# A change to a kernel

A Trainium2 kernel in Tile. Each change is traced through the code before it is run; then its result is given, and at the end why.

## The reference

~~~python
import numpy as np
import jax
import jax.numpy as jnp
def _softmax(x, axis=-1):
    return jax.nn.softmax(x, axis=axis)
def _gelu(x):
    return jax.nn.gelu(x, approximate=True)
def _silu(x):
    return jax.nn.silu(x)
def _sigmoid(x):
    return jax.nn.sigmoid(x)
def _layernorm(x, axis=-1, eps=1e-05):
    m = jnp.mean(x, axis=axis, keepdims=True)
    v = jnp.var(x, axis=axis, keepdims=True)
    return (x - m) / jnp.sqrt(v + eps)
def _scatter_add(tgt, idx, src, axis=0):
    return tgt.at[idx].add(src)
def _segment_sum(src, seg, n):
    return jax.ops.segment_sum(src, seg, n)
kernel_name = 'mk_prb_d1_jaxref_r4_6e888b'
def setup_inputs(seed: int=0):
    np.random.seed(seed)
    _w = jnp.asarray
    def _L0_attn_setup():
        import jax, jax.numpy as jnp
        import numpy as np
        D_MODEL = 256
        N_HEADS = 16
        HEAD_DIM = D_MODEL // N_HEADS
        BATCH = 2
        SEQ = 512
        def _alibi_bias(seq_len, n_heads, dtype):
            slopes = 1.0 / 2.0 ** (jnp.arange(n_heads, dtype=dtype) / n_heads)
            rel = jnp.arange(seq_len, dtype=dtype)[None, :] - jnp.arange(seq_len, dtype=dtype)[:, None]
            return slopes[:, None, None] * rel[None, :, :]
        key = jax.random.key(seed)
        ks = jax.random.split(key, 9)
        s = 0.02
        return {'x': jax.random.normal(ks[0], (BATCH, SEQ, D_MODEL), dtype=jnp.float32), 'Wq': jax.random.normal(ks[1], (D_MODEL, D_MODEL), dtype=jnp.float32) * s, 'bq': jnp.zeros((D_MODEL,), dtype=jnp.float32), 'Wk': jax.random.normal(ks[2], (D_MODEL, D_MODEL), dtype=jnp.float32) * s, 'bk': jnp.zeros((D_MODEL,), dtype=jnp.float32), 'Wv': jax.random.normal(ks[3], (D_MODEL, D_MODEL), dtype=jnp.float32) * s, 'bv': jnp.zeros((D_MODEL,), dtype=jnp.float32), 'Wo': jax.random.normal(ks[4], (D_MODEL, D_MODEL), dtype=jnp.float32) * s, 'bo': jnpp_zeros() if False else jnp.zeros((D_MODEL,), dtype=jnp.float32)}
    _L0_attn_in = _L0_attn_setup()
    def _L0_ffn_setup():
        import jax, jax.numpy as jnp
        import numpy as np
        B, T, C = (4, 512, 256)
        E = 8
        K = 2
        H = 352
        HS = 352 * 2
        key = jax.random.key(seed)
        k = jax.random.split(key, 8)
        s = 0.02
        return {'x': jax.random.normal(k[0], (B, T, C), jnp.float32), 'Wg': jax.random.normal(k[1], (C, E), jnp.float32) * s, 'W1': jax.random.normal(k[2], (E, C, H), jnp.float32) * s, 'W2': jax.random.normal(k[3], (E, C, H), jnp.float32) * s, 'W3': jax.random.normal(k[4], (E, H, C), jnp.float32) * s, 'Ws1': jax.random.normal(k[5], (C, HS), jnp.float32) * s, 'Ws2': jax.random.normal(k[6], (C, HS), jnp.float32) * s, 'Ws3': jax.random.normal(k[7], (HS, C), jnp.float32) * s}
    _L0_ffn_in = _L0_ffn_setup()
    _d = {'L0_attn_x': _L0_attn_in['x'], 'L0_attn_Wq': _L0_attn_in['Wq'], 'L0_attn_bq': _L0_attn_in['bq'], 'L0_attn_Wk': _L0_attn_in['Wk'], 'L0_attn_bk': _L0_attn_in['bk'], 'L0_attn_Wv': _L0_attn_in['Wv'], 'L0_attn_bv': _L0_attn_in['bv'], 'L0_attn_Wo': _L0_attn_in['Wo'], 'L0_attn_bo': _L0_attn_in['bo'], 'L0_ffn_Wg': _L0_ffn_in['Wg'], 'L0_ffn_W1': _L0_ffn_in['W1'], 'L0_ffn_W2': _L0_ffn_in['W2'], 'L0_ffn_W3': _L0_ffn_in['W3'], 'L0_ffn_Ws1': _L0_ffn_in['Ws1'], 'L0_ffn_Ws2': _L0_ffn_in['Ws2'], 'L0_ffn_Ws3': _L0_ffn_in['Ws3']}
    _x0 = _d['L0_attn_x']
    _d['L0_attn_x'] = jax.random.normal(jax.random.fold_in(jax.random.key(seed), 1), (8, 1024, 256), dtype=_x0.dtype)
    del _x0
    return _d
def reference(L0_attn_x, L0_attn_Wq, L0_attn_bq, L0_attn_Wk, L0_attn_bk, L0_attn_Wv, L0_attn_bv, L0_attn_Wo, L0_attn_bo, L0_ffn_Wg, L0_ffn_W1, L0_ffn_W2, L0_ffn_W3, L0_ffn_Ws1, L0_ffn_Ws2, L0_ffn_Ws3):
    def _L0_attn_ref(x, Wq, bq, Wk, bk, Wv, bv, Wo, bo):
        import jax, jax.numpy as jnp
        import numpy as np
        D_MODEL = 256
        N_HEADS = 16
        HEAD_DIM = D_MODEL // N_HEADS
        BATCH = 2
        SEQ = 512
        def _alibi_bias(seq_len, n_heads, dtype):
            slopes = 1.0 / 2.0 ** (jnp.arange(n_heads, dtype=dtype) / n_heads)
            rel = jnp.arange(seq_len, dtype=dtype)[None, :] - jnp.arange(seq_len, dtype=dtype)[:, None]
            return slopes[:, None, None] * rel[None, :, :]
        B, S, D = x.shape
        H, Hd = (N_HEADS, HEAD_DIM)
        scale = Hd ** (-0.5)
        Q = (x @ Wq + bq).reshape(B, S, H, Hd)
        K = (x @ Wk + bk).reshape(B, S, H, Hd)
        V = (x @ Wv + bv).reshape(B, S, H, Hd)
        scores = jnp.einsum('bqhd,bkhd->bhqk', Q, K) * scale
        scores = scores + _alibi_bias(S, H, x.dtype)[None]
        attn = jax.nn.softmax(scores, axis=-1)
        out = jnp.einsum('bhqk,bkhd->bqhd', attn, V).reshape(B, S, D)
        return out @ Wo + bo
    def _L0_ffn_ref(x, Wg, W1, W2, W3, Ws1, Ws2, Ws3):
        import jax, jax.numpy as jnp
        import numpy as np
        B, T, C = (4, 512, 256)
        E = 8
        K = 2
        H = 352
        HS = 352 * 2
        b, t, c = x.shape
        xf = x.reshape(-1, c)
        n = xf.shape[0]
        router = xf @ Wg
        top_logits, idx = jax.lax.top_k(router, K)
        probs = jax.nn.softmax(top_logits.astype(jnp.float32), axis=-1).astype(x.dtype)
        w = jnp.zeros((n, E), x.dtype).at[jnp.arange(n)[:, None], idx].add(probs)
        h = jax.nn.silu(jnp.einsum('tc,ech->eth', xf, W1)) * jnp.einsum('tc,ech->eth', xf, W2)
        y = jnp.einsum('eth,ehc,te->tc', h, W3, w)
        y = y.reshape(b, t, c)
        hs = jax.nn.silu(xf @ Ws1) * (xf @ Ws2)
        y = y + (hs @ Ws3).reshape(b, t, c)
        return y
    x = L0_attn_x
    xn = _layernorm(x, axis=-1)
    x = x + _L0_attn_ref(xn, L0_attn_Wq, L0_attn_bq, L0_attn_Wk, L0_attn_bk, L0_attn_Wv, L0_attn_bv, L0_attn_Wo, L0_attn_bo) + _L0_ffn_ref(xn, L0_ffn_Wg, L0_ffn_W1, L0_ffn_W2, L0_ffn_W3, L0_ffn_Ws1, L0_ffn_Ws2, L0_ffn_Ws3)
    return x
_drawn_inputs = setup_inputs
def setup_inputs(seed=0):
    import zlib
    import numpy as np
    out = dict(_drawn_inputs(seed))
    spreads = {'L0_attn_bq': (0.0, 2.0),
     'L0_attn_bk': (0.0, 2.0),
     'L0_attn_bv': (0.0, 0.392),
     'L0_attn_bo': (0.0, 0.1)}
    factors = {'L0_attn_Wq': 8.0,
     'L0_attn_Wk': 8.0,
     'L0_ffn_Wg': 4.662,
     'L0_ffn_W1': 4.072,
     'L0_ffn_W2': 4.033,
     'L0_ffn_W3': 4.029,
     'L0_ffn_Ws1': 3.24,
     'L0_ffn_Ws2': 3.211,
     'L0_ffn_Ws3': 3.213}
    for name, (base, spread) in spreads.items():
        noise = np.random.default_rng([zlib.crc32(name.encode()), seed]).standard_normal(out[name].shape)
        drawn = base * np.exp(spread * noise) if base else spread * noise
        out[name] = jnp.asarray(drawn.astype(out[name].dtype))
    for name, factor in factors.items():
        out[name] = (out[name] * factor).astype(out[name].dtype)
    return out
~~~

## The kernel

This version passes the check below. Parts that the changes do not touch are left out, as marked.

~~~python
import heapq
from contextlib import ExitStack, nullcontext
import concourse.bass as bass
import concourse.tile as tile
from concourse import mybir
from concourse.masks import make_identity
from concourse._compat import with_exitstack
F32 = mybir.dt.float32
F32R = mybir.dt.float32r
I32 = mybir.dt.int32
U32 = mybir.dt.uint32
AF = mybir.ActivationFunctionType
ALU = mybir.AluOpType
AX = mybir.AxisListType
PSUM = bass.MemoryType.PSUM
DRAM = bass.MemoryType.DRAM
D = 256
H = 16
HD = 16
S = 1024
E = 8
HID = 352
GRP = 256
EPS = 1e-5
BLK = ((0, 128), (128, 128), (256, 96))
W1O, W2O, W3O = 0, 2 * HID, 4 * HID
PARTS = ((0, 0), (1, 0), (0, 1))
KROWS = 50
NSLOT = 4
ET = mybir.EngineType
ORDERED = {ET.PE}
# ... lines 32 to 38 stand in the diff
MXG = 620
STG = 1000
PQ = 2
LC = 4
# ... lines 43 to 48 stand in the diff
SLOW = 1
NSI = (2,6)
PJ0 = 1
PJ1 = 2
LEAD = 3
MIX = 'nnpnns'
BUFS = {"w12": 2, "oh": 3, "ln": 2}
LNW = 3 * HID
@with_exitstack
def block_kernel(ctx: ExitStack, tc, x, Wq, bq, Wk, bk, Wv, bv, Wo, bo,
                 Wg, W1, W2, W3, Ws1, Ws2, Ws3, out):
    nc = tc.nc
    NB = x.shape[0]
    NT = NB * S
    T = NT // 128
# ... lines 64 to 66 left out
    def nc_pool_dma(out, in_):
        return nc.gpsimd.dma_start(out=f32(out), in_=f32(in_))
    def dma(out, in_):
        return nc.sync.dma_start(out=f32(out), in_=f32(in_))
    if ORDERED:
        ctx.enter_context(tc.manual_schedule(engines=ORDERED))
    const = ctx.enter_context(tc.tile_pool(name="const", bufs=1))
    sb = ctx.enter_context(tc.tile_pool(name="sb", bufs=2))
    ps = ctx.enter_context(tc.tile_pool(name="ps", bufs=2, space=PSUM))
    dr = ctx.enter_context(tc.tile_pool(name="dr", bufs=1, space=DRAM))
    def gen_bank(shape, name):
        return ps.tile(shape, F32, tag="gen", bufs=3, name=name)
    w12d = dr.tile([E + 2, 128, 2 * W3O], F32R, name="w12d")
    w3d = dr.tile([E + 2, 128, 6 * D], F32R, name="w3d")
    qkd = [dr.tile([2, D, 3, S], F32R, name=f"qkd{b}") for b in range(NB)]
    vd = [dr.tile([128, 8, H, HD + 1], F32, name=f"vd{b}") for b in range(NB)]
    base = [dr.tile([128, 8, D], F32, name=f"base{b}") for b in range(NB)]
    xhd = [dr.tile([128, 8, D], F32, name=f"xhd{b}") for b in range(NB)]
# ... lines 85 to 98 stand in the diff
        return sb.tile([128, 4 * D if tag == "ln" else LNW], F32, tag=tag,
                       bufs=2 if tag == "ln" else 1, name=name)
# ... lines 101 to 131 stand in the diff
        nc.gpsimd.memset(sl[:, h:h + 1], 1.0 / 2.0 ** (h / H))
    sl2 = slope.rearrange("o (h t) -> o h t", t=2)
    shi = sb.tile([1, H], F32R, tag="mx", bufs=2, name="shi")
# ... lines 135 to 170 stand in the diff
    gexp = const.tile([1, NG], I32, name="gexp")
    wo = const.tile([128, 2, 2, D], F32R, name="wo")
    bob = const.tile([128, D], F32, name="bob")
    def later_constants():
        wos = sb.tile([128, 2, D], F32, tag="xs", bufs=XSB, name="wos")
        for j in range(4):
            for i in range(2):
                r = 32 * j + HD * i
                dma(out=wos[r:r + HD],
# ... lines 180 to 189 stand in the diff
        p = gen_bank([128, 2, GRP], "tp")
        for c in range(2):
            for k in range(2):
                nc.tensor.transpose(p[:, c, k * 128:(k + 1) * 128],
                                    src[:, k, c * 128:(c + 1) * 128], ident)
        nc.scalar.copy(xt[:, 0], p)
        nc.vector.tensor_tensor(xt[:, 1], p, xt[:, 0].bitcast(F32), ALU.subtract)
        return xt
    def ln_half(b, q, xt):
        stats = sb.tile([128, 4, 6], F32, tag="lns", bufs=2, name="stats")
        mv = sb.tile([128, 4, 2], F32, tag="lnm", bufs=2, name="mv")
# ... lines 201 to 206 stand in the diff
        ri = r.bitcast(I32)
# ... lines 208 to 214 stand in the diff
        for k in range(4):
# ... lines 216 to 228 stand in the diff
        p = gen_bank([128, 2, GRP], "qp")
        for qk, w in enumerate((wq, wk)):
            n = 0
            for c in range(2):
                for (pa, pb) in PARTS:
                    nc.tensor.matmul(p[:, qk], w[:, pa, c, m * 128:(m + 1) * 128], xt[:, pb, c],
                                     start=n == 0, stop=n == 5)
                    n += 1
        t = sb.tile([128, 2, GRP], F32, tag="t", bufs=3, name="qf")
        nc.vector.tensor_tensor(t, p, bqk[:, m].unsqueeze(2).to_broadcast([128, 2, GRP]), ALU.add)
        st = sb.tile([128, 2, 2, GRP], F32R, tag="qs", bufs=2, name="qs")
        nc.scalar.copy(st[:, 0], t)
        lo_engine().tensor_tensor(st[:, 1], t, st[:, 0].bitcast(F32), ALU.subtract)
        ms, us = slice(m * 128, (m + 1) * 128), slice(u * GRP, (u + 1) * GRP)
        for qk in range(2):
            hi = 0 if qk == 0 else 1
            dma(out=qkd[b][qk, ms, hi:hi + 2, us],
                in_=st[:, 0, qk].unsqueeze(1).to_broadcast([128, 2, GRP]))
            dma(out=qkd[b][qk, ms, 2 if qk == 0 else 0, us], in_=st[:, 1, qk])
        yield 1310
    def project_v(b, u, xt):
# ... lines 250 to 254 left out
        for k in range(2):
            p = gen_bank([128, D + E], "vp")
            n = 0
            for c in range(2):
                for (pa, pb) in PARTS:
                    nc.tensor.matmul(p, xt[:, pa, c, k * 128:(k + 1) * 128], wv[:, pb, c],
                                     start=n == 0, stop=n == 5)
                    n += 1
            nc.vector.tensor_tensor(vs[:, k, :, 0:HD], p[:, :D].rearrange("p (h d) -> p h d", d=HD),
                                    bvb.rearrange("p (h d) -> p h d", d=HD), ALU.add)
            nc.vector.tensor_copy(logits[:, 8 * b + 2 * u + k], p[:, D:])
            if k == 1 and b > 1:
                dma(out=vd[b][:, 2 * u:2 * u + 2], in_=vs)
            yield 675
    projected = set()
    def norm(first):
        halves = [(b, q) for b in range(NB) for q in range(2)]
        nts, xhs = dict(enumerate(first)), {}
        def load(h):
# ... lines 274 to 310 stand in the diff
        t = 8 * b + 2 * g + h // 2
        i = t % NSLOT
        assert loaded[i, 0] == loaded[i, 1] == t
        return qst[i], kst[i], 64 * (h % 2)
    def load_slot(t, kdma=None, only=(0, 1)):
        if t >= 8 * NB:
            return
        b, s = divmod(t, 8)
        m, s = divmod(s, 4)
# ... lines 320 to 326 stand in the diff
                    out=dst[64 * j:64 * j + 3 * HD],
                    in_=qkd[b][qk, HD * hh:HD * hh + HD].rearrange("d r s -> (d r) s"))
                if qk == 0:
                    dma(out=dst[64 * j + 48:64 * j + 50], in_=qext[2 * hh:2 * hh + 2])
    maxed = set()
    def rowmax(b, g, qh):
        mx = sb.tile([128, 2, 4, 4], F32, tag="mx", bufs=2, name="mx")
        for s in range(2):
            for qb in range(4):
                for hf in range(2):
                    for h in (2 * s, 2 * s + 1):
                        q, k, r0 = stack(b, g, h)
                        p = ps.tile([128, 512], F32, tag="mx", bufs=2, name="mxp")
                        q0 = qh * 512 + qb * 128
                        nc.tensor.matmul(p, q[r0:r0 + KROWS, q0:q0 + 128],
                                         k[r0:r0 + KROWS, hf * 512:(hf + 1) * 512],
                                         start=True, stop=True)
                        nc.vector.tensor_reduce(mx[:, hf, h, qb:qb + 1], p, AX.X, ALU.max,
                                                negate=True)
                        yield 216
        maxed.add((b, g, qh))
        nm = sb.tile([128, 16], F32, tag="nm", bufs=2, name="nm")
        nc.vector.tensor_tensor(nm.rearrange("p (h q) -> p h q", q=4), mx[:, 0], mx[:, 1], ALU.min)
        yield 0
        p = gen_bank([16, 128], "nmt")
        nc.tensor.transpose(p, nm, ident)
        hl = sb.tile([16, 2, 128], F32R, tag="nmr", bufs=1, name="nmr")
        nc.scalar.copy(hl[:, 0], p)
        nc.vector.tensor_tensor(hl[:, 1], p, hl[:, 0].bitcast(F32), ALU.subtract)
        md = dr.tile([2, 16, 128], F32R, tag="md", bufs=2, name="md")
        dma(out=md.rearrange("r q t -> q r t"), in_=hl)
        for h in range(4):
            q, k, r0 = stack(b, g, h)
            dma(out=q[r0 + 50:r0 + 52, qh * 512:(qh + 1) * 512],
                in_=md[:, 4 * h:4 * h + 4].rearrange("r q t -> r (q t)"))
        yield 110
# ... lines 363 to 365 left out
    def scores(b, g, qh, kb, h):
        q, k, r0 = stack(b, g, h)
        p = ps.tile([128, 512], F32, tag="st", bufs=2, name="st")
# ... lines 369 to 379 left out
    def normalize(b, g, qh):
        ot = sb.tile([128, 16, 32], F32, tag="t", bufs=3, name="ot")
        nc.vector.transpose(ot.rearrange("p k t -> p (k t)"), o)
        rc = sb.tile([128, 16], F32, tag="rc16", bufs=2, name="rcp")
# ... lines 384 to 391 left out
        oh = sb.tile([128, 2, 512], F32R, tag="oh", bufs=3, name="oh")
        nc.scalar.copy(oh[:, 0], on2)
        lo_engine().tensor_tensor(oh[:, 1], on2, oh[:, 0].bitcast(F32), ALU.subtract)
        ohs[b, g // 2, qh] = oh
    def outproj(b, qh, tp):
        p = gen_bank([128, 2, D], "op")
        for k in range(2):
            t0 = (2 * tp + k) * 128
            n = 0
            for pr in range(2):
                for pa, pb in PARTS:
                    nc.tensor.matmul(p[:, k], ohs[b, pr, qh][:, pa, t0:t0 + 128], wo[:, pb, pr],
# ... lines 404 to 412 stand in the diff
    adding = set()
    xv = [x[b].rearrange("(t p) d -> p t d", p=128) for b in range(NB)]
    outv = [out[b].rearrange("(t p) d -> p t d", p=128) for b in range(NB)]
    def load_base(b, u, parts=1):
        assert (b, u) not in adding
        n = parts_left.get((b, u), 3)
        bs = sb.tile([128, 2, D], F32, tag="xs", bufs=XSB, name="bs")
        dma(out=bs, in_=(xv if n == 3 else base)[b][:, 2 * u:2 * u + 2])
        parts_left[b, u] = n - parts
        return bs, (base if n > parts else outv)[b][:, 2 * u:2 * u + 2]
    def w12_tile(name):
        return sb.tile([128, 2, W3O], F32R, tag="w12", bufs=2, name=name)
    def w3_tile(name):
        return sb.tile([128, 2, 3 * D], F32R, tag="w3", bufs=2, name=name)
    def flat(t):
        return t.rearrange("p t n -> p (t n)")
    def prep(e):
# ... lines 430 to 433 left out
        for src, dst, o0, stride in jobs:
            m, n = src.shape
            t = ln_tile("wp", "wp")
            st = t[:, 0:n]
            wb = t[:, n:3 * n].bitcast(F32R).rearrange("p (t n) -> p t n", t=2)
            if m < 128:
                nc.gpsimd.memset(st[m:128], 0.0)
            dma(out=st[:m], in_=src)
            split(wb[:, 0], wb[:, 1], st)
            dma(out=dst.rearrange("p (t n) -> p t n", n=stride)[:, :, o0:o0 + n], in_=wb)
            yield 1
    def shared_at(i, c, n):
        if n == 5:
            return c, 10 * 128
        if i == 0:
            return (0, (3 * c + n) * 128) if n < 3 else (1, (2 * c + n - 3) * 128)
        return (0, (6 + 2 * c + n) * 128) if n < 2 else (1, (4 + 3 * c + n - 2) * 128)
# ... lines 451 to 485 stand in the diff
    def route():
# ... lines 487 to 493 stand in the diff
        smt = sb.tile([128, 4, T], F32, tag="rsm", bufs=1, name="smt")
        sm = [smt[:, i] for i in range(4)]
        m1, m2, i1, r1 = sm
        ei = sb.tile([128, E], I32, tag="rei", bufs=1, name="ei")
        nc.gpsimd.iota(ei, pattern=[[1, E]], base=0, channel_multiplier=0)
# ... lines 499 to 501 left out
        nc.vector.tensor_scalar(em, ef, -float(E), None, ALU.add)
        def eb(t):
            return t.unsqueeze(1).to_broadcast([128, T, E])
        def tb(t):
            return t.unsqueeze(2).to_broadcast([128, T, E])
        def argtop(src, m, oh):
            nc.vector.tensor_reduce(m, src, AX.X, ALU.max)
            nc.vector.tensor_tensor(w, src, tb(m), ALU.is_equal)
            nc.vector.tensor_tensor(w, w, eb(em), ALU.mult)
# ... lines 511 to 518 stand in the diff
        nc.vector.reciprocal(prob[:, 0], m1)
        nc.vector.tensor_tensor(prob[:, 1], m2, prob[:, 0], ALU.mult)
        nc.vector.tensor_tensor(w, oh1, oh2, ALU.add)
        upper = sb.tile([128, 128], F32, tag="rup", bufs=1, name="upper")
        nc.gpsimd.memset(upper, 1.0)
        nc.gpsimd.affine_select(out=upper, in_=upper, pattern=[[1, 128]], compare_op=ALU.is_gt,
                                fill=0.0, base=0, channel_multiplier=-1)
        yield 1
        pre = ps.tile([128, n], F32, tag="mx", bufs=2, name="pre")
        nc.tensor.matmul(pre, upper, w.rearrange("p t e -> p (t e)"), start=True, stop=True)
        tot = ps.tile([128, n], F32, tag="mx", bufs=2, name="tot")
        nc.tensor.matmul(tot, ones.bitcast(F32), w.rearrange("p t e -> p (t e)"), start=True, stop=True)
        nc.vector.tensor_copy(cum, tot.rearrange("p (t e) -> p t e", e=E))
        nc.vector.tensor_tensor(w, pre.rearrange("p (t e) -> p t e", e=E), cum, ALU.subtract)
        a, c = cum, u
        step = 1
        while step < T:
            nc.vector.tensor_copy(c[:, 0:step], a[:, 0:step])
# ... lines 537 to 543 stand in the diff
        end = sb.tile([128, 2, E], F32, tag="rend", bufs=1, name="end")
        pad = sb.tile([128, E], F32, tag="rpad", bufs=1, name="pad")
        nc.vector.tensor_copy(pad, cnt)
        nc.vector.tensor_copy(end[:, 0], pad)
        ea, eo = end[:, 0], end[:, 1]
        for step in (1, 2, 4):
            nc.vector.tensor_copy(eo[:, 0:step], ea[:, 0:step])
            nc.vector.tensor_tensor(eo[:, step:], ea[:, step:], ea[:, :E - step], ALU.add)
            ea, eo = eo, ea
        nc.vector.tensor_tensor(eo, ea, pad, ALU.subtract)
        zi = sb.tile([128, 2, E], F32, tag="rzf", bufs=1, name="zi")
        pi = sb.tile([128, 1], I32, tag="rpi", bufs=1, name="pi")
        pf = sb.tile([128, 1], F32, tag="rpf", bufs=1, name="pf")
        nc.gpsimd.iota(pi, pattern=[[0, 1]], base=0, channel_multiplier=1)
        nc.vector.tensor_copy(pf, pi)
        for k in range(2):
# ... lines 560 to 571 stand in the diff
        nc.vector.tensor_copy(gf, gi)
        ge = ln_tile("ge", "wp")[0:1, 0:NG * E].rearrange("p (g e) -> p g e", e=E)
        nc.vector.tensor_tensor(ge, gf.unsqueeze(2).to_broadcast([1, NG, E]),
                                ea[0:1].unsqueeze(1).to_broadcast([1, NG, E]), ALU.is_ge)
        nc.vector.tensor_reduce(gf, ge, AX.X, ALU.add)
# ... lines 577 to 580 left out
    def scatter_rows(group, jobs):
        done = []
        for ix, src in jobs:
            ins = nc.gpsimd.indirect_dma_start(
                out=xsd[:, :], out_offset=bass.IndirectOffsetOnAxis(ap=ix, axis=0),
                in_=src, in_offset=None).ins
            if done:
                tc.declare_no_dep(ins, group=group, reason="rows of different slots")
            if fence:
                tc.add_manual_dep(ins, fence[0].name, SYNC, reason="rows of xsd")
            tc.add_to_no_dep_group(group, ins)
            done.append(ins)
            yield
        f = sb.tile([1, 8], F32, tag="rgd", bufs=2, name="done")
        fence[:] = [nc.gpsimd.memset(f, 0.0).ins]
# ... lines 596 to 602 stand in the diff
            pass
        def jobs():
            def load(t):
                xr = ln_tile("xr", t // 4)[:, :4 * D].rearrange("p (t d) -> p t d", d=D)
# ... lines 607 to 609 left out
            for t in range(0, T, 4):
                nxt = load(t + 4) if t + 4 < T else None
# ... lines 612 to 614 left out
                xr = nxt
        yield from scatter_rows("tokens", jobs())
    def gated(p, m, hh, n, stacked=False):
# ... lines 618 to 621 left out
        h = sb.tile([128, GRP], F32, tag="h1", bufs=3, name="h")
        nc.vector.scalar_tensor_tensor(h[:m], t[:m], 0.5, b, ALU.mult, ALU.mult)
        hi = hh[:m, 0, n]
# ... lines 625 to 663 left out
        return sb.tile([128, 2, 3, GRP], F32R, tag="hhl", bufs=2, name="hh")
# ... lines 665 to 674 left out
    def experts(after):
        last = []
        w12, w3, xs, xts, hhs = {}, {}, {}, {}, {}
# ... lines 678 to 684 left out
        def load_x(g):
            if g < NG:
                xs[g] = ln_tile("xs", g)[:, :2 * D].rearrange("p (k d) -> p k d", d=D)
                ins = (dma if g > 4 else nc_pool_dma)(out=xs[g], in_=xsd[g * GRP:(g + 1) * GRP].rearrange("(k p) d -> p k d", p=128))
                tc.add_manual_dep(ins.ins, fence[0].name, SYNC, reason="rows of xsd")
# ... lines 690 to 698 left out
            load(g, w12, w12d, w12_tile("w12"))
            load(g, w3, w3d, w3_tile("w3"))
# ... lines 701 to 708 left out
                    load(g + 1, w3, w3d, w3_tile("w3"))
# ... lines 710 to 718 left out
                load(g + 2, w12, w12d, w12_tile("w12"))
# ... lines 720 to 741 left out
    def load_xt(b, u):
        xt = sb.tile([128, 2, 2, GRP], F32R, tag="xT", bufs=XTB, name="xtu")
        dma(out=xt, in_=xtd[b][:, :, :, u * GRP:(u + 1) * GRP])
        return xt
    def shared(todo, weights, others=None, resident={}):
        w12, w3 = zip(*weights)
# ... lines 748 to 751 left out
        def finish(b, u, p, hh, end):
            bs, dst = load_base(b, u, 2 if end else 1)
# ... lines 754 to 761 left out
        def alone():
            if pending:
                b, u, end = pending.pop()
                bs, dst = load_base(b, u)
# ... lines 766 to 774 left out
        for i, (b, u) in enumerate(todo):
# ... lines 776 to 792 left out
            yield from shared_hidden(xts[i], w12, hb, 5)
            last = (b, u, p, hb, end)
        yield from finish(*last)
        while others or pending:
            alone()
            yield 1
    def load_shared(weights, i):
        e, k = divmod(i, 2)
        t = (w12_tile, w3_tile)[k]("ws")
        dma(out=flat(t), in_=(w12d, w3d)[k][E + e])
        if not k:
            weights.append([])
# ... lines 805 to 826 stand in the diff
    def filler():
        sh = shared(early, weights, None, xts0) if early else iter(())
        for i in range(16):
            if i in NSI:
                next(ns, None)
            c = next(sh, None)
            if c is not None:
                yield c
            if i == LS:
                with tc.issue_after(ln_dma[0]):
                    for t in range(2, 4):
                        load_slot(t)
# ... lines 839 to 842 left out
        while more:
# ... lines 844 to 847 left out
            for step in MIX:
                gen = {"s": sh, "n": ns, "p": pr}[step]
# ... lines 850 to 855 left out
        for _ in route():
# ... lines 857 to 861 left out
        scattering.append(1)
        for c in sh:
            yield c
            for _ in range(SCP):
                next(sc, None)
        for _ in sc:
            pass
        scattering.clear()
        ws = []
        first = {}
        def after(i):
            if i == 0 and rest:
                first[rest[0]] = load_xt(*rest[0])
# ... lines 875 to 883 stand in the diff
    fl = filler()
    if NB == 1:
        drain(fl)
    units = [(b, g, qh, kb) for b in range(NB) for g in range(4) for qh in range(2) for kb in range(8)]
    def fill(n):
        for _ in range(n):
# ... lines 890 to 897 stand in the diff
    fast = (NB * 64 - SLOW * slow) / (NB * 64 - slow)
    def at(i):
        return tau * (SLOW * min(i, slow) + fast * max(0, i - slow))
    def due(t, f, kind=None):
        heapq.heappush(events, (t, len(seen), f, kind))
        seen.append(0)
    seen = []
    es = {}
    def front(n, half):
        def f():
            u = units[n]
            es.setdefault(n, [])
            assert u[:3] in maxed, (u, clock[0] / tau)
# ... lines 911 to 924 left out
    def back(n):
        def f():
            b, g, qh, kb = units[n]
# ... lines 928 to 935 left out
    apart = {"mx": MXG, "st": STG}
    last = dict.fromkeys(apart, -1e9)
    def chain(gen, i, step, kind=None):
        def f():
            c = next(gen, None)
            if c is None:
                return 0
            if c == 0:
                due(clock[0] + 2500, f)
            else:
                i[0] += step
                due(at(i[0]), f, kind)
# ... lines 948 to 957 stand in the diff
        def f():
            load_slot(t, None, (qk,))
            return 0
        return f
    for n, (b, g, qh, kb) in enumerate(units):
        due(at(n), front(n, 0), "st")
        due(at(n + .5), front(n, 1), "st")
        due(at(n + 1) + 700, back(n))
        if kb == 0 and n + 16 < len(units):
# ... lines 967 to 973 stand in the diff
        clock[0] = t if c is None else clock[0] + c
    while events:
        t, i, f, kind = heapq.heappop(events)
        if clock[0] < t:
# ... lines 978 to 980 left out
        if kind and clock[0] < last[kind] + apart[kind]:
            held = [(t, i, f, kind)]
            while events and events[0][0] <= clock[0] and held[-1][3] == kind:
                held.append(heapq.heappop(events))
            t, i, f, kind = held.pop() if held[-1][3] != kind else held.pop(0)
            for h in held:
# ... lines 987 to 994 left out
    drain(fl)
# ... lines 996 to 998 left out
def kernel(**inputs):
# ... lines 1000 to 1006 left out
    for name in _INS:
        a = _np.ascontiguousarray(inputs[name])
        arrays[f"in_{name}_dram"] = a
        args.append(nc.dram_tensor(f"in_{name}_dram", a.shape, _mybir.dt.from_np(a.dtype), kind="ExternalInput").ap())
    args.append(nc.dram_tensor("out_0_dram", inputs['L0_attn_x'].shape, F32, kind="ExternalOutput").ap())
# ... lines 1012 to 1015 left out
~~~

## The check

Each version is built for the chip and then run in the instruction-level simulator with its race detector on. The run must end, and the outputs must be finite and agree with the reference within bounds. A version can fail by a data race, a semaphore race, a deadlock, NaN or inf, wrong values, a read of memory that it has not written, or a refusal by the build. The simulator fills memory that was never written with NaN and refuses most reads of bytes that still belong to an earlier tile. Tile gives a tile its slot at its first write; tiles of one tag take their slots in the order in which the code first writes them, while other ready work may be reordered; a deadlock over slots is found when the kernel is built.

## Change 1, to the kernel above

~~~diff
--- before.py
+++ after.py
@@ -32,7 +32,7 @@
 XSB = 3
 EB = 6
 EARLY = 5
-TF = 1
+TF = 1.01
 SCP = 2
 SPR = .5
 LATE = 1000
@@ -43,6 +43,14 @@
 LS = 4
 RW = 12
 NPAUSE = 1
+PRE = {ET.Activation,ET.SP,ET.DVE,ET.Pool}
+KP = 3
+KS = 0
+PX = 3
+HPO = 1000
+KE = 3
+WARM = 20
+LQ = 0
 XTN = 2
 XTB = 3
 SLOWN = 64
@@ -85,14 +93,18 @@
     xtd = [dr.tile([128, 2, 2, S], F32R, name=f"xtd{b}") for b in range(NB)]
     xsd = dr.tile([NG * GRP, D], F32, name="xsd")
     yd = dr.tile([NG * GRP, D], F32, name="yd")
-    ident = const.tile([128, 128], F32, name="ident")
-    make_identity(nc, ident)
+    prologue = ExitStack()
+    prologue.enter_context(tc.manual_schedule(engines=PRE))
     scattering = []
     def lo_engine():
         return nc.vector if scattering else nc.gpsimd
-    def split(hi, lo, src, eng=nc.vector):
-        nc.scalar.copy(hi, src)
-        eng.tensor_tensor(lo, src, hi.bitcast(F32), ALU.subtract)
+    def split(hi, lo, src, eng=nc.vector, scale=None):
+        if scale is None:
+            nc.scalar.copy(hi, src)
+            eng.tensor_tensor(lo, src, hi.bitcast(F32), ALU.subtract)
+        else:
+            nc.scalar.activation(hi, src, AF.Copy, scale=scale)
+            eng.scalar_tensor_tensor(lo, src, scale, hi.bitcast(F32), ALU.mult, ALU.subtract)
     def ln_tile(name, tag="ln"):
         i = tag if isinstance(tag, int) else None
         tag = tag if i is None else ("ln", "wp", "ln", "wqkv2")[i % 4]
@@ -101,31 +113,59 @@
     ln_dma = []
     def ln_load(b, q):
         nt = ln_tile("xln")[:, :4 * D].rearrange("p (t d) -> p t d", d=D)
-        ln_dma[:] = [dma(out=nt, in_=x[b].rearrange("(t p) d -> p t d", p=128)[:, 4 * q:4 * q + 4]).ins]
+        ln_dma[:] = [(nc_pool_dma if 0 < 2 * b + q - 1 <= LQ else dma)(out=nt, in_=x[b].rearrange("(t p) d -> p t d", p=128)[:, 4 * q:4 * q + 4]).ins]
         return nt
     ln0 = [ln_load(0, q) for q in range(2)]
-    wqkv = []
+    wsts = []
     for i, w in enumerate((Wq, Wk, Wv)):
         n = D + E if i == 2 else D
         st = (sb.tile([128, 2, n], F32, tag="t", bufs=3, name="wst") if i == 2 else
               sb.tile([128, 2, n], F32, tag="xs", bufs=XSB, name="wst"))
         dma(out=st[:, :, :D], in_=w.rearrange("(c p) n -> p c n", p=128))
-        if i == 0:
-            nc.gpsimd.tensor_scalar(st, st, HD ** -0.5, None, ALU.mult)
         if i == 2:
             dma(out=st[:, :, D:], in_=Wg.rearrange("(c p) e -> p c e", p=128))
-        wt = sb.tile([128, 2, 2, n], F32R, tag=f"wqkv{i}", bufs=1, name="wt")
-        split(wt[:, 0], wt[:, 1], st, nc.gpsimd)
-        wqkv.append(wt)
-    wq, wk, wv = wqkv
+        wsts.append(st)
     bqk = const.tile([128, 2, 2], F32, name="bqk")
     dma(out=bqk[:, :, 0], in_=bq.rearrange("(c p) -> p c", p=128))
     dma(out=bqk[:, :, 1], in_=bk.rearrange("(c p) -> p c", p=128))
-    nc.gpsimd.tensor_scalar(bqk[:, :, 0], bqk[:, :, 0], HD ** -0.5, None, ALU.mult)
     bvb = const.tile([128, D], F32, name="bvb")
     dma(out=bvb, in_=bv.partition_broadcast(128))
+    resident = []
+    for w in (Ws1, Ws2):
+        st = sb.tile([128, 2, 2 * HID], F32, tag="hhl", bufs=2, name="wst")
+        dma(out=st, in_=w.rearrange("(c p) n -> p c n", p=128))
+        resident.append(st)
+    for j in range(2):
+        st = sb.tile([128, 3, D], F32, tag="oh", bufs=3, name="wst3")
+        r0 = 384 * j
+        m = 3 if j == 0 else 2
+        dma(out=st[:, 0:m], in_=Ws3[r0:r0 + 128 * m].rearrange("(c p) n -> p c n", p=128))
+        if j == 1:
+            for r in range(2):
+                dma(out=st[64 * r:64 * r + 64, 2], in_=Ws3[640:704])
+        resident.append(st)
+    ones = const.tile([128, 128], F32R, name="ones")
+    one = sb.tile([128, 128], F32, tag="h1", bufs=3, name="one")
+    nc.vector.memset(one, 1.0)
+    nc.vector.tensor_copy(ones, one)
+    warm = ps.tile([128, 512], F32, tag="st", bufs=2, name="warm")
+    for _ in range(WARM):
+        nc.tensor.matmul(warm, ones, ones[:, 0:1].to_broadcast([128, 512]), start=True, stop=True)
+    ident = const.tile([128, 128], F32, name="ident")
+    make_identity(nc, ident)
     qst = [const.tile([128, S], F32R, name=f"qst{i}") for i in range(NSLOT)]
     kst = [const.tile([128, S], F32R, name=f"kst{i}") for i in range(NSLOT)]
+    qext = dr.tile([2 * H, S], F32R, name="qext")
+    kext = dr.tile([4, S], F32R, name="kext")
+    one2 = sb.tile([2, 512], F32R, tag="e", bufs=EB, name="one2")
+    nc.gpsimd.memset(one2.bitcast(F32), 1.0)
+    for hf in range(2):
+        pos = sb.tile([2, 512], F32R, tag="e", bufs=EB, name="pos")
+        posi = sb.tile([2, 512], I32, tag="e", bufs=EB, name="posi")
+        nc.gpsimd.iota(posi, pattern=[[1, 512]], base=1 - S + 512 * hf, channel_multiplier=0)
+        nc.vector.tensor_copy(pos, posi)
+        dma(out=kext[0:2, hf * 512:(hf + 1) * 512], in_=pos)
+        dma(out=kext[2:4, hf * 512:(hf + 1) * 512], in_=one2)
     slope = sb.tile([1, 2 * H], F32, tag="nm", bufs=2, name="slope")
     sl = sb.tile([1, H], F32, tag="nm", bufs=2, name="sl")
     for h in range(H):
@@ -135,36 +175,28 @@
     nc.scalar.copy(shi, sl)
     nc.gpsimd.tensor_copy(sl2[:, :, 0], shi.bitcast(F32))
     nc.gpsimd.tensor_tensor(sl2[:, :, 1], sl, shi.bitcast(F32), ALU.subtract)
-    qext = dr.tile([2 * H, S], F32R, name="qext")
-    kext = dr.tile([4, S], F32R, name="kext")
-    onerow = sb.tile([1, 512], F32, tag="t", bufs=3, name="onerow")
-    nc.gpsimd.memset(onerow, 1.0)
-    def slopes():
-        for hf in range(2):
-            p = gen_bank([2 * H, 512], "slp")
-            nc.tensor.matmul(p, slope, onerow, start=True, stop=True)
-            qes = sb.tile([2 * H, 512], F32R, tag="e", bufs=EB, name="qes")
-            nc.scalar.copy(qes, p)
-            dma(out=qext[:, hf * 512:(hf + 1) * 512], in_=qes)
-    one2 = sb.tile([2, 512], F32R, tag="e", bufs=EB, name="one2")
-    nc.gpsimd.memset(one2.bitcast(F32), 1.0)
-    for hf in range(2):
-        pos = sb.tile([2, 512], F32R, tag="e", bufs=EB, name="pos")
-        posi = sb.tile([2, 512], I32, tag="e", bufs=EB, name="posi")
-        nc.gpsimd.iota(posi, pattern=[[1, 512]], base=1 - S + 512 * hf, channel_multiplier=0)
-        nc.gpsimd.tensor_copy(pos, posi)
-        dma(out=kext[0:2, hf * 512:(hf + 1) * 512], in_=pos)
-        dma(out=kext[2:4, hf * 512:(hf + 1) * 512], in_=one2)
-    for i in range(NSLOT):
-        for j in range(2):
-            dma(out=kst[i][64 * j + 48:64 * j + 52], in_=kext[:, :])
+    sld = dr.tile([2 * H, 1], F32, name="sld")
+    slc = sb.tile([2 * H, 1], F32, tag="rc", bufs=1, name="slc")
+    dma(out=sld.rearrange("(o h) t -> o (h t)", o=1), in_=slope)
+    def extra_rows():
+        for i in range(NSLOT):
+            for j in range(2):
+                dma(out=kst[i][64 * j + 48:64 * j + 52], in_=kext[:, :])
+    wqkv = []
+    for i, st in enumerate(wsts):
+        wt = sb.tile([128, 2, 2, st.shape[2]], F32R, tag=f"wqkv{i}", bufs=1, name="wt")
+        split(wt[:, 0], wt[:, 1], st, nc.gpsimd if i else nc.vector, HD ** -0.5 if i == 0 else None)
+        wqkv.append(wt)
+    wq, wk, wv = wqkv
+    nc.gpsimd.tensor_scalar(bqk[:, :, 0], bqk[:, :, 0], HD ** -0.5, None, ALU.mult)
     vt = [const.tile([128, 8, H, HD + 1], F32, name=f"vt{i}") for i in range(2)]
     for v in vt:
         nc.gpsimd.memset(v[:, :, :, HD], 1.0)
-    ones = const.tile([128, 128], F32R, name="ones")
-    one = sb.tile([128, 128], F32, tag="h1", bufs=3, name="one")
-    nc.vector.memset(one, 1.0)
-    nc.vector.tensor_copy(ones, one)
+    def slopes():
+        qes = sb.tile([2 * H, 512], F32R, tag="e", bufs=EB, name="qes")
+        nc.vector.tensor_copy(qes, slc.to_broadcast([2 * H, 512]))
+        for hf in range(2):
+            dma(out=qext[:, hf * 512:(hf + 1) * 512], in_=qes)
     zslots = const.tile([128, 2, E], U32, name="zslots")
     slots = const.tile([128, 2, T], U32, name="slots")
     prob = const.tile([128, 2, T], F32, name="prob")
@@ -180,10 +212,13 @@
                     in_=Wo.rearrange("(p i j d) n -> i j d p n", i=2, j=4, d=HD)[i, j])
         split(wo[:, 0], wo[:, 1], wos)
         dma(out=bob, in_=bo.partition_broadcast(128))
-        zt = sb.tile([128, 2, D], F32, tag="e", bufs=EB, name="zt")
+        zt = sb.tile([128, 2, D], F32, tag="oh", bufs=3, name="zt")
         nc.gpsimd.memset(zt, 0.0)
         for g in range(2 * NT // GRP, NG):
             dma(out=xsd[g * GRP:(g + 1) * GRP].rearrange("(k p) d -> p k d", p=128), in_=zt)
+    def drain(gen):
+        for _ in gen:
+            pass
     logits = sb.tile([128, T, E], F32, tag="gy0", bufs=1, name="logits")
     def transpose_split(src, name, tag="xT", bufs=XTB):
         xt = sb.tile([128, 2, 2, GRP], F32R, tag=tag, bufs=bufs, name=name)
@@ -201,6 +236,7 @@
         for k in range(4):
             nc.vector.bn_stats(stats[:, k], xt[:, k])
             nc.vector.bn_aggr(mv[:, k], stats[:, k])
+        yield
         ve = sb.tile([128, 4], F32, tag="ln1", bufs=2, name="ve")
         nc.vector.tensor_scalar(ve, mv[:, :, 1], EPS, None, ALU.add)
         r = sb.tile([128, 4], F32, tag="ln2", bufs=2, name="r")
@@ -208,7 +244,7 @@
         nc.vector.tensor_scalar(ri, ve.bitcast(I32), 1, None, ALU.logical_shift_right)
         nc.vector.tensor_scalar(ri, ri, -1.0, float(0x5F3759DF), ALU.mult, ALU.add)
         w = sb.tile([128, 4], F32, tag="ln3", bufs=2, name="w")
-        for _ in range(4):
+        for _ in range(3):
             nc.vector.tensor_tensor(w, r, r, ALU.mult)
             nc.vector.scalar_tensor_tensor(w, w, -0.5, ve, ALU.mult, ALU.mult)
             nc.vector.scalar_tensor_tensor(r, w, 1.5, r, ALU.add, ALU.mult)
@@ -216,13 +252,12 @@
             nc.vector.tensor_scalar(xt[:, k], xt[:, k], mv[:, k, 0:1], r[:, k:k + 1],
                                     ALU.subtract, ALU.mult)
         dma(out=xhd[b][:, 4 * q:4 * q + 4], in_=xt)
-        return xt
     def transposed(b, u, xh):
         src = xh[:, 2 * (u % 2):2 * (u % 2) + 2]
-        if b == 0:
-            xtt = xts0[b, u] = transpose_split(src, "xtt")
-        else:
-            xtt = transpose_split(src, "xtt", "xTn", XTN)
+        if b == 0 and u > 0:
+            xts0[b, u] = transpose_split(src, "xtt")
+            return xts0[b, u]
+        xtt = transpose_split(src, "xtt", "xTn", XTN)
         dma(out=xtd[b][:, :, :, u * GRP:(u + 1) * GRP], in_=xtt)
         return xtt
     def project_qk(b, m, u, xt):
@@ -274,37 +309,46 @@
             if h < len(halves):
                 nts[h] = ln_load(*halves[h])
         def ln(h):
-            if h < len(halves):
-                xhs[h] = ln_half(*halves[h], nts.pop(h))
-        ln(0)
-        xtt = None
+            if h < len(halves) and h not in xhs:
+                xhs[h] = nts.pop(h)
+                return ln_half(*halves[h], xhs[h])
+            return iter(())
+        drain(ln(0))
+        second = ln(1)
+        next(second)
+        xtt, held = None, []
         todo = [(h, u) for h in range(len(halves)) for u in (2 * halves[h][1], 2 * halves[h][1] + 1)]
         for i, (h, u) in enumerate(todo):
             b = halves[h][0]
             if xtt is None:
                 xtt = transposed(b, u, xhs[h])
+                if i == 0:
+                    drain(second)
                 yield 460
             yield from project_qk(b, 0, u, xtt)
-            if u % 2 == 0:
-                ln(h + 1)
-            else:
+            projected.add((b, u, 0))
+            if u % 2 == 1:
                 load(h + 2)
-            def ahead():
-                if i + 1 < len(todo) and (b, u) != (0, 3):
+            elif i != 2:
+                drain(ln(h + 1))
+            def ahead(late=False):
+                if i + 1 < len(todo) and (late or (b, u) != (0, 3)):
                     hn, un = todo[i + 1]
                     return transposed(halves[hn][0], un, xhs[hn])
-            nxt = None
-            if b == 0 or XTN > 1:
-                nxt = ahead()
-                yield 460
+            nxt = ahead()
+            yield 460
             yield from project_v(b, u, xtt)
-            yield from project_qk(b, 1, u, xtt)
-            projected.add((b, u))
-            if b and XTN == 1:
-                nxt = ahead()
-                yield 460
-                for _ in range(NPAUSE):
-                    yield 1
+            held.append((u, xtt))
+            if b or u == 3:
+                if b == 0:
+                    drain(ln(2))
+                for u, xtt in held:
+                    yield from project_qk(b, 1, u, xtt)
+                    projected.add((b, u, 1))
+                held.clear()
+                if nxt is None:
+                    nxt = ahead(True)
+                    yield 460
             xtt = nxt
     loaded = {}
     def stack(b, g, h):
@@ -320,7 +364,7 @@
         for qk in only:
             dst = (qst, kst)[qk][t % NSLOT]
             loaded[t % NSLOT, qk] = 8 * b + 4 * m + s
-            assert (b, 3) in projected
+            assert (b, 3, m) in projected
             for j in range(2):
                 hh = 8 * m + 2 * s + j
                 (kdma if qk and kdma else dma)(
@@ -404,9 +448,10 @@
                                      start=n == 0, stop=n == 5)
                     n += 1
         t0 = 4 * qh + 2 * tp
-        bs, dst = load_base(b, t0 // 2)
+        with tc.high_priority(offset=HPO):
+            bs, dst = load_base(b, t0 // 2)
+            nc.vector.tensor_tensor(bs, bs, p, ALU.add)
         lo_engine().tensor_tensor(bs, bs, bob.unsqueeze(1).to_broadcast([128, 2, D]), ALU.add)
-        nc.vector.tensor_tensor(bs, bs, p, ALU.add)
         dma(out=dst, in_=bs)
         return 1310
     parts_left = {}
@@ -451,35 +496,30 @@
     def prep_resident():
         w12 = [w12_tile("w12p") for _ in range(2)]
         w3 = [w3_tile("w3p") for _ in range(2)]
-        sts = []
-        for w in (Ws1, Ws2):
-            st = sb.tile([128, 2, 2 * HID], F32, tag="hhl", bufs=2, name="wst")
-            dma(out=st, in_=w.rearrange("(c p) n -> p c n", p=128))
-            sts.append(st)
+        sts = resident
+        yield list(zip(w12, w3))
         def chunks(i, n0, n1):
             j, w0 = shared_at(i, 0, n0)
             n = (n1 - n0) * 128
             dst = w12[j][:, :, w0:w0 + 2 * n].rearrange("p t (c n) -> p t c n", c=2)
             split(dst[:, 0], dst[:, 1], sts[i][:, :, n0 * 128:n1 * 128])
         chunks(0, 0, 3)
+        yield
         chunks(1, 0, 2)
+        yield
         chunks(1, 2, 5)
+        yield
         chunks(0, 3, 5)
+        yield
         for c in range(2):
             j, w0 = shared_at(0, c, 5)
             for i in range(2):
                 dst = w12[j][:, :, w0 + 64 * i:w0 + 64 * (i + 1)]
                 split(dst[:, 0], dst[:, 1], sts[i][:, c, 640:704])
+            yield
         for j in range(2):
-            st = sb.tile([128, 3, D], F32, tag="oh", bufs=3, name="wst3")
-            r0 = 384 * j
-            m = 3 if j == 0 else 2
-            dma(out=st[:, 0:m], in_=Ws3[r0:r0 + 128 * m].rearrange("(c p) n -> p c n", p=128))
-            if j == 1:
-                for r in range(2):
-                    dma(out=st[64 * r:64 * r + 64, 2], in_=Ws3[640:704])
-            split(w3[j][:, 0], w3[j][:, 1], flat(st))
-        return list(zip(w12, w3))
+            split(w3[j][:, 0], w3[j][:, 1], flat(sts[2 + j]))
+            yield
     def keep(e, weights):
         dma(out=w12d[e], in_=flat(weights[0]))
         dma(out=w3d[e], in_=flat(weights[1]))
@@ -487,7 +527,7 @@
         n = T * E
         big = [ln_tile(f"rt{i}", 2 * i + 1) for i in range(2)]
         buf = [bt[:, i * n:(i + 1) * n] for bt in big for i in range(2)]
-        buf.append(sb.tile([128, n], F32, tag="e", bufs=EB, name="rt4"))
+        buf.append(sb.tile([128, n], F32, tag="wqkv1", bufs=1, name="rt4"))
         oh1, oh2, w, cum, u = (bt.rearrange("p (t e) -> p t e", e=E) for bt in buf)
         L2 = cum
         L = logits
@@ -511,8 +551,10 @@
             nc.vector.tensor_reduce(i1, w, AX.X, ALU.min)
             nc.vector.tensor_tensor(oh, eb(em), tb(i1), ALU.is_equal)
         argtop(L, m1, oh1)
+        yield 1
         nc.vector.scalar_tensor_tensor(L2, oh1, -3.0e38, L, ALU.mult, ALU.add)
         argtop(L2, m2, oh2)
+        yield 1
         nc.vector.tensor_tensor(m2, m2, m1, ALU.subtract)
         nc.scalar.activation(m2, m2, AF.Exp)
         nc.vector.tensor_scalar(m1, m2, 1.0, None, ALU.add)
@@ -537,7 +579,8 @@
             nc.vector.tensor_tensor(c[:, step:], a[:, step:], a[:, :T - step], ALU.add)
             a, c = c, a
             step *= 2
-        yield 1
+            if step in (8, T):
+                yield 1
         cnt = sb.tile([128, E], I32, tag="rc", bufs=1, name="cnt")
         nc.vector.tensor_scalar(cnt, a[:, T - 1], float(GRP - 1), None, ALU.add)
         nc.vector.tensor_scalar(cnt, cnt, ~(GRP - 1), None, ALU.bitwise_and)
@@ -560,12 +603,14 @@
             nc.vector.tensor_scalar(zi[:, k], ea, float(-GRP), 0.0, ALU.add, ALU.max)
             nc.vector.tensor_scalar(zi[:, k], zi[:, k], pf, 128.0 * k, ALU.add, ALU.add)
         nc.vector.tensor_copy(zslots, zi)
+        yield 1
         nc.vector.tensor_tensor(c, a, w, ALU.add)
         nc.vector.tensor_tensor(c, c, eb(eo), ALU.add)
         for i, oh in enumerate((oh1, oh2)):
             nc.vector.tensor_tensor(w, c, oh, ALU.mult)
             nc.vector.tensor_reduce(r1, w, AX.X, ALU.add)
             nc.vector.tensor_copy(slots[:, i], r1)
+            yield 1
         gi = sb.tile([1, NG], I32, tag="rgi", bufs=1, name="gi")
         nc.gpsimd.iota(gi, pattern=[[GRP, NG]], base=0, channel_multiplier=0)
         gf = sb.tile([1, NG], F32, tag="rgf", bufs=1, name="gf")
@@ -596,7 +641,7 @@
         for ins in done:
             tc.add_manual_dep(fence[0], ins.name, SYNC, reason="rows of xsd")
     def scatter():
-        zt = sb.tile([128, D], F32, tag="e", bufs=EB, name="zs")
+        zt = sb.tile([128, D], F32, tag="wqkv0", bufs=1, name="zs")
         nc.gpsimd.memset(zt, 0.0)
         for _ in scatter_rows("zeros", ((zslots[:, k, e:e + 1], zt)
                                         for e in range(E) for k in range(2))):
@@ -805,22 +850,34 @@
         weights[-1].append(t)
     def units_of(batches):
         return [(b, u) for b in batches for u in range(4)]
-    NE = min(EARLY, NB - 1)
-    early, rest = units_of(range(NE)), units_of(range(NE, NB))
+    NE = min(EARLY, 4 * (NB - 1))
+    early, rest = units_of(range(NB))[:NE], units_of(range(NB))[:NE - 1:-1]
     xts0 = {}
     ns = norm(ln0)
-    k = 0
-    while (0, 3) not in projected:
+    k, done = 0, []
+    parts = prep_resident()
+    weights = next(parts)
+    while len(done) < PX:
         next(ns)
         k += 1
-        if k == 3:
-            weights = prep_resident()
-        if k == 12:
-            slopes()
-    del xts0[0, 0]
+        if k > KP:
+            next(parts, None)
+        if (0, 3, 0) in projected:
+            done.append(1)
+        if k == KE:
+            dma(out=slc, in_=sld[:, :])
+        if len(done) == 1:
+            for t in range(2):
+                load_slot(t, nc_pool_dma if t < PQ else None)
+    drain(parts)
+    extra_rows()
+    if KS:
+        prologue.close()
+        slopes()
+    else:
+        slopes()
+        prologue.close()
     early = early[1:4] + early[:1] + early[4:]
-    for t in range(2):
-        load_slot(t, nc_pool_dma if t < PQ else None)
     def preps():
         for e in range(E):
             yield from prep(e)
@@ -875,9 +932,6 @@
             load_shared(ws, i)
         yield from experts(after)
         yield from shared(rest, ws, early[::-1], first)
-    def drain(gen):
-        for _ in gen:
-            pass
     norms = (NB - 1) * 4 * 4430
     total = TF * (norms + NG * 6400 + NB * 4 * 10900)
     total += NB * 64 * (8 * 216 + 940)
@@ -890,8 +944,8 @@
             next(fl, None)
     fill(12)
     for qh in range(2):
-        for _ in rowmax(0, 0, qh):
-            fill(1)
+        for c in rowmax(0, 0, qh):
+            fill(1 if c else 5)
     events = []
     tau = total / (NB * 64)
     slow = min(SLOWN, NB * 32)
@@ -948,10 +1002,10 @@
             return c
         i = [i]
         due(at(i[0]), f, kind)
-    def load_v(b):
+    def load_v(b, t):
         def f():
-            assert (b, 3) in projected
-            dma(out=vt[b % 2].rearrange("p t h d -> p t (h d)"), in_=vd[b].rearrange("p t h d -> p t (h d)"))
+            assert (b, 3, 1) in projected
+            dma(out=vt[b % 2][:, t].rearrange("p h d -> p (h d)"), in_=vd[b][:, t].rearrange("p h d -> p (h d)"))
             return 0
         return f
     def loads(t, qk):
@@ -967,7 +1021,8 @@
             chain(rowmax(*units[n + 16][:3]), n + LEAD, 1 / 4, "mx")
         if qh == 0 and kb == 0:
             if g == 0 and 0 < b < NB - 1:
-                due(at(n + 2), load_v(b + 1))
+                for t in range(8):
+                    due(at(n + 2 + 4 * t), load_v(b + 1, t))
     clock = [0.0]
     def filler_or_wait(t):
         c = next(fl, None)
~~~

### Trace

1. Diff, in order.
 - Constants: TF, and PRE, KP, KS, PX, HPO, KE, WARM, LQ.
 - Prologue: `manual_schedule` over ACT, SP, DVE, Pool. `split` gains a scale. `ln_load` may use the Pool queue.
 - Weights: stage loads first (tags xs, t). Shared weights go early into hhl (2) and oh (2). `ones` moves up, 20 warm matmuls go into tag st, and identity comes later.
 - Slopes: the matmul form is replaced by DRAM `sld`, then `slc` (tag rc), then a broadcast copy into `qes`, then `qext`. `extra_rows` writes kst rows 48:52 of each half.
 - `zt` moves to tag oh. `ln_half` becomes a generator with 3 Newton steps. `transposed` puts batch 0 unit 0 in xTn.
 - `norm` holds the m=1 projections of batch 0, and `projected` now has (b, u, m).
 - `outproj` order, `prep_resident` as a generator, `rt4` in wqkv1, `zs` in wqkv0, route yields, `rest` reversed.
 - Prologue loop: `load_slot` moved inside it; `extra_rows` and `slopes` follow it. `load_v` is split into 8 pieces.

2. Scaled split. `nc.scalar.activation(hi, src, AF.Copy, scale=scale)` gives the rounded src/4, and `lo` = src·0.25 − hi on VectorE. Only i == 0 passes a scale, with `nc.vector`; the others use the old path on Pool. HD ** -0.5 = 0.25 is exact, so hi + lo matches the old pre-scaled value. All operands are SBUF.

3. Warm matmuls. `ones` is written by `nc.vector.tensor_copy(ones, one)` before the first of them. The output is 512 fp32 = 2048 bytes, one bank, each with start and stop. Nobody reads `warm`, and each score matmul's start would clear its bits. The moving operand has step 0 within its partition, which reads legal SBUF. Closed.

4. Tags held in the prologue. xs takes Wq and Wk, 2 of 3. Tag t takes Wv and then the `qf` of each `project_qk`, over its 3 slots. Tag e takes one2, pos, posi, pos, posi, then `qes`: 6 of 6. hhl takes 2 of 2, read by `split` in `prep_resident`, which `drain(parts)` finishes before the prologue ends. oh takes 2 of 3, with `zt` or a later `oh` as third. rc has one slot: `slc` is read in `slopes`, and `cnt` in `route` comes far later. No writer here needs a slot whose last reader is traced after it on the same ordered queue.

5. `norm`, first trips. `drain(ln(0))` finishes half 0, and `next(second)` does the statistics of half 1. i=0 (h=0,u=0): transpose into xTn, then `drain(second)`, project m=0, ahead transposes u=1. i=1: `load(2)` needs half 0's ln slot; its last transpose (u=1) was traced at i=0. i=2: no ln. i=3: `load(3)` needs half 1's slot; u=3 was transposed at i=2. Then V, `drain(ln(2))`, and m=1 for the four held units. These occupy one xTn and three xT slots, against XTN 2 and XTB 3. The late `ahead(True)` takes the second xTn slot. i=4: half 3 is normalized by `drain(ln(3))`. It fits.

6. Newton with 3 steps: starting at about 3.4e-2 relative error, 1.5e² gives about 1.7e-3, 4.5e-6, then 3e-11. Below fp32 rounding.

7. Shared units, NB = 8: NE = min(5, 28) = 5. early = (0,0),(0,1),(0,2),(0,3),(1,0), reordered to begin with (0,1). rest is indices 31 down to 5, 27 units, with no overlap. xts0 has (0,1..3); (0,0) was sent to `xtd` by `transposed`. The fetch of units not in xts0 is in left-out lines.

8. Prologue loop. Each trip calls `next(ns)`. `projected.add((b, u, 0))` for u=3 precedes the yield 460, so `done` reaches 1 there, 2 after V k=0 and 3 after V k=1, where the loop ends. V of batch 0 is thus all traced. At `len(done) == 1`, `load_slot(0)` and `load_slot(1)` run with m = 0, and `assert (b, 3, m) in projected` holds.

9. What do those two calls read? For qk 0 and 1: `qkd[b][qk, ...]` with m=0 rows, written by `project_qk(0, 0, u)` for u 0..3. For qk == 0 also `dma(out=dst[64 * j + 48:64 * j + 50], in_=qext[2 * hh:2 * hh + 2])`. With t=0, hh = 0, 1: qext rows 0:4. With t=1, hh = 2, 3: rows 4:8. Is `qext` written by then? Its only printed writer is `dma(out=qext[:, hf * 512:(hf + 1) * 512], in_=qes)` inside `slopes()`. The old loop called `slopes()` at k == 12 and `load_slot` after the loop. Now `slopes()` stands after `drain(parts)` and `extra_rows()`, with KS = 0 selecting the else branch: still after the loop. The trip at k == KE = 3 only fills `slc`, not `qext`.

10. Could a dependency repair that order? Dependencies come from the order of tracing: the load is an earlier reader and the write a later one, so the write waits for the read. SP is moreover under `manual_schedule` here, so its queue issues the four qext reads first. No later printed line reloads slots 0 and 1 before `rowmax(0, 0, qh)`: the filler loads t = 2, 3 only. The reads of qext[0:8] therefore fetch DRAM bytes nobody has written, on every schedule.

11. Consequence: qst[0] and qst[1] rows 48:50 and 112:114 get the unwritten fill. `rowmax` takes `q[r0:r0 + KROWS]` with KROWS = 50, so both rows enter the contraction and the maxima become NaN, if the run gets so far.

12. kst rows 48:52: `extra_rows()` comes after the loads of kst rows 0:48. The rows are disjoint, and it is traced before the first `rowmax`. `kext` is written at the top. This part is ordered.

13. `load_v`: pieces at n+2+4t, the last at n+30, and batch b+1 starts at n+64. The buffer vt[(b+1)%2] belonged to batch b−1, whose last `back` is due at `at(n) + 700`, before the first piece at n+2, so it is traced first and the tile dependency makes the piece wait for it. Assert (b,3,1) depends on filler progress, whose pacing lines are partly left out.

14. `outproj`: bs + p, then + bob; one rounding order changes. `rt4` needs 64·8·4 = 2048 bytes in wqkv1's 4096. `zs` is 1024 bytes in wqkv0. Both sit after the last projection if `norm` is exhausted before `route`; those lines are left out.

15. Weighing: the moved `load_slot` against the late `slopes()` is certain on every schedule and comes in the prologue, ahead of anything in the main loop. The forecast is a read of never-written DRAM (`qext`). NaN is the same fault seen later, and a build refusal of a tile read before its first write is a lesser possibility.

Verdict before the run: it reads memory that it has not written, or goes out of bounds (chance of passing: 4 in 100).

### Result

The version produced NaN or inf.

~~~text
NonfiniteError: qext_178 has 2048 nan elements, 100%
~~~

## Trying a fix

Step 9 found this fault: slot loads for t = 0 and 1 precede `slopes()`. In the message, 2048 is 2 rows × 1024 of one `qext[2 * hh:2 * hh + 2]` read, 100% unwritten. The repair must trace `slopes()` before those loads, after the KE trip.

~~~diff
--- before.py
+++ after.py
@@ -868,14 +868,10 @@
             dma(out=slc, in_=sld[:, :])
         if len(done) == 1:
+            slopes()
             for t in range(2):
                 load_slot(t, nc_pool_dma if t < PQ else None)
     drain(parts)
     extra_rows()
-    if KS:
-        prologue.close()
-        slopes()
-    else:
-        slopes()
-        prologue.close()
+    prologue.close()
     early = early[1:4] + early[:1] + early[4:]
     def preps():
~~~

`len(done)` equals 1 on one trip only, well after `k == KE` fills `slc`, so both `qext` halves are written before the four reads, which then wait for them. `qes` remains the sixth printed tile of tag e, with EB = 6, and its copy waits only on earlier work. `extra_rows()` still precedes `rowmax`. The remaining risk is a later fault, in the left-out filler or slot reuse, that the early stop hid. Chance of passing: 86 in 100.

The patched version passed the check.

The pass confirms that tracing `slopes()` ahead of the two slot loads ends the unwritten reads; the patched version was not run on a chip. The patch cures the fault. It also places the `qes` copy and the `qext` writes earlier in the VectorE and SP queues, which `PRE` keeps in traced order. It gives up the `KS` choice of where the late call stands, so `KS = 0` now selects nothing. The removal of those branches was not tested alone. No other printed load shows this slip.

## Why change 1 failed

The deciding rule is in the task's check: memory that was never written is NaN. Dependencies follow traced order, so a write cannot serve a read traced before it. Before the change, `slopes()` ran inside the prologue loop at `k == 12` and both `load_slot` calls stood after that loop.

The fault would be there on a chip too (not run): the code's order makes the DMA take whatever DRAM holds into rows that `q[r0:r0 + KROWS]` contracts.

The trace in hindsight. The cause was found, but the form of failure was forecast wrongly: a read of unwritten memory was expected as the report, and NaN was reported. Steps 9 and 10 decided it.

Step 15 is false in "NaN is the same fault seen later": the message names `qext` itself, so NaN was met at the read and was the first report.

The result settles whether the build would refuse the read: it did not. The patched version settles the doubts left by left-out lines in steps 7, 13 and 14 as far as this check goes; it keeps the warm matmuls, held projections, split `load_v` and reused tags. No second fault was named.

To carry over. When a read is moved earlier, or a write later, in a kernel whose dependencies follow traced order, list every tensor or tile read and confirm that each write whose data the read needs, including one inside a helper function called elsewhere, is traced before it.
